# A change to a kernel

A Trainium2 kernel in Tile for eight cores. Each change is traced through the code before it is run; then its result is given, and at the end why.

## The inputs

From the reference program:

~~~python
kernel_name = 'mk_conv_preact_d1_conv_nhwc768_r2_8650c2'
_drawn_inputs = setup_float32
def setup_float32(seed: int=0):
    np.random.seed(seed)
    _w = jnp.asarray
    def _rec_inputs():
        import jax
        import jax.numpy as jnp
        _gk = jax.random.key(0)
        x = -0.0002221 + 1 * jax.random.normal(jax.random.fold_in(_gk, 1), (8, 32, 32, 384), jnp.float32)
        return x
    x = _rec_inputs()
    def _L0_conv_setup():
        import jax, jax.numpy as jnp
        import numpy as np
        DIM = 384
        NUM_BLOCKS = 4
        BLOCK = DIM // NUM_BLOCKS
        SCALE = 0.02
        def _block_mul(t, w):
            return jnp.einsum('...bd,bdk->...bk', t, w)
        key = jax.random.key(0)
        ks = jax.random.split(key, 7)
        x = jax.random.normal(ks[0], (8, 32, 32, DIM), dtype=jnp.float32)
        w1 = SCALE * jax.random.normal(ks[1], (2, NUM_BLOCKS, BLOCK, BLOCK), dtype=jnp.float32)
        b1 = SCALE * jax.random.normal(ks[2], (2, NUM_BLOCKS, BLOCK), dtype=jnp.float32)
        w2 = SCALE * jax.random.normal(ks[3], (2, NUM_BLOCKS, BLOCK, BLOCK), dtype=jnp.float32)
        b2 = SCALE * jax.random.normal(ks[4], (2, NUM_BLOCKS, BLOCK), dtype=jnp.float32)
        lim = 1.0 / np.sqrt(DIM)
        bias_w = jax.random.uniform(ks[5], (DIM, DIM), minval=-lim, maxval=lim, dtype=jnp.float32)
        bias_b = jax.random.uniform(ks[6], (DIM,), minval=-lim, maxval=lim, dtype=jnp.float32)
        return {'x': x, 'w1': w1, 'b1': b1, 'w2': w2, 'b2': b2, 'bias_w': bias_w, 'bias_b': bias_b}
    _L0_conv_all = _L0_conv_setup()
    _L0_conv_in = {k: v for k, v in _L0_conv_all.items() if k in ('w1', 'b1', 'w2', 'b2', 'bias_w', 'bias_b')}
    del _L0_conv_all
    return {'x': x, 'L0_conv_w1': _L0_conv_in['w1'], 'L0_conv_b1': _L0_conv_in['b1'], 'L0_conv_w2': _L0_conv_in['w2'], 'L0_conv_b2': _L0_conv_in['b2'], 'L0_conv_bias_w': _L0_conv_in['bias_w'], 'L0_conv_bias_b': _L0_conv_in['bias_b']}
def setup_float32(seed=0):
    import zlib
    import numpy as np
    out = dict(_drawn_inputs(seed))
    spreads = {}
    factors = {'L0_conv_b1': 8.0}
    for name, (base, spread) in spreads.items():
        noise = np.random.default_rng([zlib.crc32(name.encode()), seed]).standard_normal(out[name].shape)
        drawn = base * np.exp(spread * noise) if base else spread * noise
        out[name] = jnp.asarray(drawn.astype(out[name].dtype))
    for name, factor in factors.items():
        out[name] = (out[name] * factor).astype(out[name].dtype)
    return out
def setup_inputs():
    return {k: jnp.asarray(v).astype(jnp.bfloat16) for k, v in setup_float32(0).items()}
~~~

## The kernel

This version passes the check below.

~~~python
import numpy as np
import ml_dtypes
from concourse import mybir, bass
from concourse.libnrt import PhysicalAddress, get_dma_mask_from_physical, logical_to_physical_core_id
BF = mybir.dt.bfloat16
F32 = mybir.dt.float32
AF = mybir.ActivationFunctionType
ALU = mybir.AluOpType
def input_shard_spec():
    return {"x": (("core_a", "core_b", "hbm"), None, None, None)}
def _tables():
    th = 2 * np.pi / 32
    n = np.arange(32)
    D = np.zeros((4, 32, 16, 4, 2))
    for h4 in range(4):
        for k in range(16):
            D[h4, :, k, h4, 0] = np.cos(th * k * n)
            D[h4, :, k, h4, 1] = -np.sin(th * k * n)
        D[h4, :, 0, h4, 1] = np.cos(np.pi * n)
    D = D.reshape(128, 128)
    I = np.eye(128)
    C = np.cos(th * np.outer(n, n))
    S = np.sin(th * np.outer(n, n))
    G3 = np.zeros((2, 32, 2, 2, 2, 32))
    for k in range(2):
        G3[k, :, 0, 0, k] = C / 32
        G3[k, :, 0, 1, k] = -S / 32
        G3[k, :, 1, 0, k] = S / 32
        G3[k, :, 1, 1, k] = C / 32
    G32 = np.tile(G3[0][:, :, :, 0].reshape(32, 128), (4, 1))
    G3 = G3.reshape(2, 8, 4, 256).transpose(1, 0, 2, 3)
    G3 = np.tile(G3.reshape(64, 256), (2, 1))
    C5 = C.reshape(32, 4, 2, 4) / 32
    S5 = S.reshape(32, 4, 2, 4) / 32
    HA = np.zeros((2, 2, 32, 2, 2, 4, 2, 2, 4, 2))
    for k in range(2):
        for w in range(2):
            HA[k, w, :, k, 0, :, :, w, :, 0] = C5
            HA[k, w, :, k, 1, :, :, w, :, 0] = -S5
            HA[k, w, :, k, 0, :, :, w, :, 1] = S5
            HA[k, w, :, k, 1, :, :, w, :, 1] = C5
    H0 = HA[:, :, :, 0].copy()
    H0[0, 0, :, :, :, :, 0, :, 1] = 0
    HA = HA.reshape(128, 512)
    H0 = H0.reshape(128, 256)
    H16 = np.zeros((128, 4, 2, 2, 4, 2))
    H16[0:32, :, :, 0, :, 1] = C5
    H16[32:64, :, :, 0, :, 1] = -S5
    H16[65, :, :, 0, :, 0] = 1.0
    H16 = H16.reshape(128, 128)
    W7 = np.zeros((4, 2, 2, 4, 2, 2, 2, 4, 32))
    for p in range(8):
        for kk in range(2):
            kw = 2 * p + kk
            re = (1.0 if kw == 0 else 2.0) * np.cos(th * kw * n)
            im = np.cos(np.pi * n) if kw == 0 else -2.0 * np.sin(th * kw * n)
            for h4 in range(4):
                for e in range(2):
                    W7[p % 4, e, kk, h4, 0, p // 4, e, h4] = re
                    W7[p % 4, e, kk, h4, 1, p // 4, e, h4] = im
    W7 = W7.reshape(128, 512)
    WB = np.zeros((128, 4, 32))
    kw = np.arange(1, 16)[:, None]
    WB[66, 0] = 1.0 + 2.0 * np.cos(th * kw * n).sum(0) + np.cos(np.pi * n)
    WB[64, 0] = WB[67, 0] = -2.0 * np.sin(th * kw * n).sum(0)
    WB = WB.reshape(128, 128)
    g = np.arange(96) // 12
    A = (g[:, None] == g[None, :]) / 12288.0
    bf = lambda a: np.ascontiguousarray(a).astype(ml_dtypes.bfloat16)
    return (bf(np.concatenate([D, I], 1)),
            bf(np.concatenate([G3, G32], 1)),
            bf(np.concatenate([HA, H0, H16, WB, W7], 1)), A.astype(np.float32))
def kernel(tc, ins, outs):
    nc = tc.nc
    x = ins["x"]
    out = outs[0]
    tA, tB, tC, tM = _tables()
    dA = nc.inline_tensor(tA, name="tab_a")
    dB = nc.inline_tensor(tB, name="tab_b")
    dC = nc.inline_tensor(tC, name="tab_c")
    dM = nc.inline_tensor(tM, name="tab_m")
    xv = x.rearrange("b h w c -> (b h w) c").rearrange("(t p) c -> p t c", p=128)
    ov = out.rearrange("b h w c -> (b h w) c").rearrange("(r t p) c -> r p t c", p=128, r=8)
    E = mybir.EngineType
    with tc.sbuf_pool(name="sb", bufs=1) as pool:
        xs = pool.tile([128, 8, 384], BF, name="xs")
        ta = pool.tile([128, 256], BF, name="ta")
        tb = pool.tile([128, 384], BF, name="tb")
        tcc = pool.tile([128, 1536], BF, name="tcc")
        mm = pool.tile([96, 96], F32, name="mm")
        xsq = pool.tile([128, 8, 384], BF, name="xsq")
        w1c = pool.tile([96, 4, 2, 2, 96], BF, name="w1c")
        w2i = pool.tile([128, 3, 96], BF, name="w2i")
        w2n = pool.tile([96, 2, 4, 96], BF, name="w2n")
        w4 = pool.tile([128, 2, 2, 3, 96], BF, name="w4")
        bwn = pool.tile([128, 3, 384], BF, name="bwn")
        b2c = pool.tile([96, 4], BF, name="b2c")
        scr = pool.tile([128, 2], F32, name="scr")
        eps = pool.tile([128, 1], F32, name="eps")
        ones = pool.tile([128, 1], BF, name="ones")
        wrm = pool.tile([128, 512], BF, name="wrm")
        T24 = pool.tile([128, 4, 96], BF, name="T24")
        gat = pool.tile([128, 8, 8, 384], BF, name="gat")
        osb = pool.tile([128, 8, 384], BF, name="osb")
        Dm = ta[:, 0:128]
        Id = ta[:, 128:256]
        G3 = tb[:, 0:256].rearrange("p (i n) -> p i n", i=2)
        G32 = tb[:, 256:384].rearrange("p (i n) -> p i n", i=2)
        HA = tcc[:, 0:512].rearrange("p (k i t m) -> p k i t m", k=2, i=2, t=4)
        H0 = tcc[:, 512:768].rearrange("p (i t m) -> p i t m", i=2, t=4)
        H16 = tcc[:, 768:896].rearrange("p (t m) -> p t m", t=4)
        WB = tcc[:, 896:1024]
        W7 = tcc[:, 1024:1536].rearrange("p (q e m) -> p q e m", q=2, e=2)
        nc.vector.memset(wrm[:], 0.0)
        nc.vector.memset(scr[:], 1.0)
        nc.vector.memset(eps[:], 1e-5)
        nc.vector.memset(ones[:], 1.0)
        nc.gpsimd.memset(T24[:], 0.0)
        Y = pool.tile([97, 4, 1024], BF, name="Y")
        Yz = pool.tile([96, 4, 128], BF, name="Yz")
        Y16 = pool.tile([97, 4, 32], BF, name="Y16")
        Yr = Y[0:96].rearrange("p j (a g w h r) -> p j a g w h r", a=8, g=8, w=2, h=4)
        YW = Y[0:96].rearrange("p j (a g e) -> p (j a) g e", a=8, g=8)
        w1s = pool.tile([97, 4, 2, 192], BF, name="w1s")
        w1, w2, b1, b2 = (ins["L0_conv_" + n] for n in ("w1", "w2", "b1", "b2"))
        w2v = w2.rearrange("r b (i j) k -> (b i) r j k", j=3)
        T24f = T24[:].rearrange("p b k -> p (b k)")
        nc.sync.dma_start(out=ta[:], in_=dA[:, :])
        nc.scalar.dma_start(out=xs[:, 0:2], in_=xv[:, 0:2])
        nc.sync.dma_start(out=xs[:, 2:4], in_=xv[:, 2:4])
        nc.scalar.dma_start(out=xs[:, 4:6], in_=xv[:, 4:6])
        nc.sync.dma_start(out=xs[:, 6:8], in_=xv[:, 6:8])
        nc.sync.dma_start(out=w2n[:], in_=w2.rearrange("r b d k -> d r b k"))
        nc.sync.dma_start(out=mm[:], in_=dM[:, :])
        for r in range(2):
            nc.sync.dma_start(out=w1c[:, :, 0, 1 - r], in_=w1[1 - r].rearrange("b d k -> d b k"))
        nc.sync.dma_start(out=w1c[:, :, 1, 1], in_=w1[0].rearrange("b d k -> d b k"))
        nc.sync.dma_start(out=bwn[:], in_=ins["L0_conv_bias_w"].rearrange("(s p) c -> p s c", p=128))
        nc.sync.dma_start(out=w4[:, 0, 0], in_=w2v[:, 0])
        nc.sync.dma_start(out=w2i[:], in_=w2v[:, 1])
        for r in range(2):
            nc.sync.dma_start(out=w1s[96:97, :, 0, 96 * r:96 * r + 96], in_=b1[r:r + 1])
        nc.sync.dma_start(out=tb[:], in_=dB[:, :])
        nc.sync.dma_start(out=tcc[:], in_=dC[:, :])
        nc.sync.dma_start(out=b2c[:], in_=b2[0].rearrange("b k -> k b"))
        nc.sync.dma_start(out=T24f[67:68], in_=b2[1:2].rearrange("r b k -> r (b k)"))
        nc.sync.dma_start(out=T24f[66:67], in_=b2[0:1].rearrange("r b k -> r (b k)"))
        nc.sync.dma_start(out=T24f[65:66], in_=ins["L0_conv_bias_b"].rearrange("(o c) -> o c", o=1))
        nc.scalar.activation(out=scr[:, 1:2], in_=scr[:, 0:1], func=AF.Sqrt)
        nc.vector.memset(Y[96:97], 0.0)
        nc.vector.memset(Y[96:97].rearrange("p j (a g w h r) -> p j a g w h r", a=8, g=8, w=2, h=4)[:, :, :, 0, :, 0, 0], 32.0)
        nc.vector.memset(Y16[96:97], 0.0)
        nc.vector.memset(Y16[96:97, :, 0:1], 32.0)
        w2T = pool.tile([96, 2, 4, 96], BF, name="w2T")
        bwS = pool.tile([96, 4, 384], BF, name="bwS")
        P = [pool.tile([128, 2, 2, 4, 96], BF, name=f"P{g}") for g in range(2)]
        P4 = pool.tile([128, 2, 96], BF, name="P4")
        R = [pool.tile([128, 3, 2, 4, 32], BF, name=f"R{t}") for t in range(4)]
        R4 = pool.tile([128, 3, 2, 32], BF, name="R4")
        T2 = [pool.tile([128, 2, 2, 4, 96], BF, name=f"T2{g}") for g in range(2)]
        U = [pool.tile([128, 2, 384], BF, name=f"U{t}") for t in range(4)]
        dcs = pool.tile([96, 4, 32], F32, name="dcs")
        st = pool.tile([96, 8], F32, name="st")
        nm32 = pool.tile([96, 4], F32, name="nm32")
        m2 = pool.tile([96, 4], F32, name="m2")
        nv = pool.tile([96, 4], F32, name="nv")
        sd = pool.tile([96, 4], F32, name="sd")
        rs = pool.tile([96, 4], F32, name="rs")
        rs32 = pool.tile([96, 4], F32, name="rs32")
        mms = nc.tensor.matmul
        v, s = nc.vector, nc.scalar
        TT = [(0, 1), (2, 3)]
        with tc.manual_schedule(engines={E.PE, E.Activation, E.DVE, E.Pool}):
            def evac(dst, src, eng):
                if eng == 0:
                    s.copy(out=dst, in_=src)
                else:
                    v.tensor_copy(out=dst, in_=src)
            pA = tc.psum_pool(name="pA", bufs=1)
            p1 = tc.psum_pool(name="p1", bufs=1, side="right")
            pool_of = {"a": pA.__enter__()}
            pp = p1.__enter__()
            turn = {"a": 0, "b": 0}
            def ps(tag):
                turn[tag] ^= 1
                return pool_of[tag].tile([128, 2, 512], F32, name="ps" + tag, tag=f"{tag}{1 - turn[tag]}")
            spt = ps("a")
            sp = spt[:, 0]
            for i in range(5):
                mms(spt[:, 1], wrm[:, 0:128], wrm[:], start=True, stop=True)
            mms(sp[0:96, 0:4], wrm[:, 0:96], wrm[:, 0:4], start=True, stop=False)
            pt = [None] * 8
            def D(t):
                if t == 4:
                    pt4 = ps("a")
                    pt[t] = pt4[:, 0]
                else:
                    pt[t] = pp.tile([128, 512], F32, name="pt", tag=f"pt{(0, 1, 2, 3, 0, 0, 1, 2)[t]}")
                for b in range(4):
                    mms(pt[t][0:96, b * 128:(b + 1) * 128], xs[:, t, 96 * b:96 * b + 96], Dm, start=True, stop=True)
            def sq(t, e):
                if e == 0:
                    s.activation(out=xsq[:, t], in_=xs[:, t], func=AF.Square)
                elif e == 1:
                    v.tensor_tensor(out=xsq[:, t], in0=xs[:, t], in1=xs[:, t], op=ALU.mult)
                else:
                    nc.gpsimd.tensor_tensor(out=xsq[:, t], in0=xs[:, t], in1=xs[:, t], op=ALU.mult)
            def sqm(t, stop=False):
                for b in range(4):
                    mms(sp[0:96, b:b + 1], xsq[:, t, 96 * b:96 * b + 96], ones[:], start=False, stop=(stop and b == 3))
            def dc(t, e):
                evac(dcs[:, :, 4 * t:4 * t + 4], pt[t][0:96].rearrange("p (b n) -> p b n", b=4)[:, :, 0:8:2], e)
            def ev(t, e):
                evac(YW[:, :, t], pt[t][0:96].rearrange("p (a e) -> p a e", e=16), e)
            sq(0, 2)
            sq(1, 1)
            D(0)
            sq(2, 2)
            dc(0, 0)
            ev(0, 0)
            D(1)
            sq(3, 1)
            dc(1, 1)
            ev(1, 1)
            D(2)
            sq(4, 2)
            dc(2, 0)
            ev(2, 0)
            D(3)
            sq(5, 1)
            dc(3, 1)
            ev(3, 1)
            D(4)
            sq(6, 0)
            dc(4, 0)
            ev(4, 0)
            D(5)
            sq(7, 1)
            dc(5, 1)
            D(6)
            D(7)
            dc(6, 0)
            ev(6, 0)
            dc(7, 1)
            v.tensor_reduce(out=st[:, 0:4], in_=dcs[:], axis=mybir.AxisListType.X, op=ALU.add)
            turn["a"] = 1
            pw = ps("a")
            for t in (0, 1, 2, 3, 5, 4, 6, 7):
                sqm(t, t == 7)
            mn = pp.tile([128, 512], F32, name="pt", tag="pt3")
            mms(mn[0:96, 0:4], mm[:], st[:, 0:4], start=True, stop=True)
            fill = pp.tile([128, 512], F32, name="pt", tag="pt1")
            for w in (512, 256):
                mms(fill[:, 0:w], wrm[:, 0:128], wrm[:, 0:w], start=True, stop=True)
            ev(7, 0)
            s.copy(out=st[:, 4:8], in_=sp[0:96, 0:4])
            ev(5, 1)
            v.tensor_scalar(out=nm32[:], in0=mn[0:96, 0:4], scalar1=-32.0, scalar2=None, op0=ALU.mult)
            v.scalar_tensor_tensor(out=m2[:], in0=nm32[:], scalar=-1.0 / 32, in1=mn[0:96, 0:4], op0=ALU.mult, op1=ALU.mult)
            mms(sp[0:96, 12:16], mm[:], st[:, 4:8], start=True, stop=True)
            for r in (1, 0):
                for b in range(4):
                    mms(pw[0:96, r, b * 96:(b + 1) * 96], w2n[:, r, b], Id[0:96, 0:96], start=True, stop=True)
            nc.gpsimd.tensor_scalar(out=w1c[:, :, 1, 0], in0=w1c[:, :, 0, 1], scalar1=-1.0, scalar2=None, op0=ALU.mult)
            nc.gpsimd.tensor_copy(out=Yz[:], in_=Y[0:96, :, 1:256:2])
            nc.gpsimd.memset(Yz[:].rearrange("p j (a g w h) -> p j a g w h", a=2, g=8, w=2)[:, :, 0, :, 0, :], 0.0)
            pb = [pp.tile([128, 512], F32, name="pt", tag=f"pt{(3, 1, 2, 0)[b]}") for b in range(4)]
            for b in range(4):
                for sc in range(3):
                    mms(pb[b][0:96, sc * 128:(sc + 1) * 128], bwn[:, sc, 96 * b:96 * b + 96], Id, start=True, stop=True)
            for i in range(4):
                mms(pb[i % 4][:, 384:512], wrm[:, 0:128], wrm[:, 0:128], start=True, stop=True)
            v.tensor_tensor(out=nv[:], in0=sp[0:96, 12:16], in1=m2[:], op=ALU.subtract)
            s.activation(out=sd[:], in_=nv[:], func=AF.Sqrt, bias=eps[0:96])
            s.copy(out=w2T[:, 1], in_=pw[0:96, 1, 0:384].rearrange("p (b k) -> p b k", b=4))
            s.copy(out=w2T[:, 0], in_=pw[0:96, 0, 0:384].rearrange("p (b k) -> p b k", b=4))
            v.reciprocal(out=rs[:], in_=sd[:])
            for b in range(4):
                v.tensor_scalar(out=w1s[0:96, b].rearrange("p i k -> p (i k)"),
                                in0=w1c[:, b].rearrange("p i r k -> p (i r k)"), scalar1=rs[:, b:b + 1],
                                scalar2=None, op0=ALU.mult)
                if b == 0:
                    v.tensor_scalar(out=rs32[:], in0=rs[:], scalar1=1.0 / 32, scalar2=None, op0=ALU.mult)
            for b in range(4):
                if b == 3:
                    v.tensor_scalar(out=bwS[:, b], in0=pb[b][0:96, 0:384], scalar1=rs32[:, b:b + 1], scalar2=None,
                                    op0=ALU.mult)
                else:
                    s.mul(out=bwS[:, b], in_=pb[b][0:96, 0:384], mul=rs32[:, b:b + 1])
            p1.__exit__(None, None, None)
            p2 = tc.psum_pool(name="p2", bufs=1, side="right")
            pool_of["b"] = p2.__enter__()
            for b in range(4):
                nc.gpsimd.tensor_scalar(out=Yr[:, b, 0, :, 0, :, 0], in0=Yr[:, b, 0, :, 0, :, 0], scalar1=nm32[:, b:b + 1],
                                        scalar2=None, op0=ALU.add)
            nc.gpsimd.tensor_copy(out=Y16[0:96].rearrange("p j (g h) -> p j g h", g=8), in_=Yr[:, :, 0, :, 0, :, 1])
            nc.gpsimd.tensor_scalar(out=w4[:, 1, 0], in0=w2i[:], scalar1=-1.0, scalar2=None, op0=ALU.mult)
            def W2(pr, r, js):
                for i, j in enumerate(js):
                    for b in range(4):
                        mms(pr[32 * b:32 * b + 32, i, 384:480], w2T[:, r[i], b, j:j + 94:3], w2n[:, 1, b],
                            start=True, stop=True)
            def S2(g):
                pr = [ps("ab"[g]), ps("ab"[g])]
                if g == 0:
                    W2(pr[0], (1, 1), (0, 1))
                else:
                    W2(pr[0], (0, 0), (0, 1))
                    W2(pr[1], (0, 1), (2, 2))
                for b in range(4):
                    for i, t in reversed(list(enumerate(TT[g]))):
                        o = pr[b // 2][:, b % 2, 192 * i:192 * i + 192]
                        mms(o, Y[:, b, 256 * t:256 * t + 256:2], w1s[:, b, 0], start=True, stop=False)
                        mms(o, Yz[:, b] if t == 0 else Y[0:96, b, 256 * t + 1:256 * t + 256:2], w1s[0:96, b, 1],
                            start=False, stop=True)
                    if g == 0 and b == 3:
                        for r in range(2):
                            for c in range(4):
                                lo, hi = 32 * c, 32 * c + 32
                                mms(pr[1][lo:hi, r, 384:480], Y16[:, c], w1s[:, c, 0, 96 * r:96 * r + 96], start=True, stop=True,
                                    tile_position=(0, lo))
                    if b % 2:
                        k = b // 2
                        evac(P[g][:, :, :, 2 * k:2 * k + 2].rearrange("p t r b k -> p b (t r) k"),
                             pr[k][:, :, 0:384].rearrange("p b (a k) -> p b a k", a=4), k)
                if g == 0:
                    evac(P4[:], pr[1][:, :, 384:480], 1)
                    s.mul(out=w4[:, 1, 1, 0:2], in_=pr[0][:, :, 384:480], mul=-1.0)
                    nc.gpsimd.tensor_tensor(out=w4[:, 1, 1, 0:2], in0=w4[:, 1, 1, 0:2], in1=w4[:, 0, 0, 0:2], op=ALU.add)
                else:
                    s.copy(out=w4[:, 0, 1, 0:2], in_=pr[0][:, :, 384:480])
                    v.tensor_copy(out=w4[:, 0, 1, 2], in_=pr[1][:, 0, 384:480])
                    v.scalar_tensor_tensor(out=w4[:, 1, 1, 2], in0=pr[1][:, 1, 384:480], scalar=-1.0, in1=w4[:, 0, 0, 2],
                                           op0=ALU.mult, op1=ALU.add)
            def S3(g):
                pr = [ps("ab"[g]), ps("ab"[g])]
                if g == 1:
                    for j in range(3):
                        for ri in range(2):
                            for b in range(4):
                                lo, hi = 32 * b, 32 * b + 32
                                o = pr[0][lo:hi, j // 2, 384 + 64 * (j % 2):448 + 64 * (j % 2)]
                                mms(o, P4[lo:hi, ri, j:j + 94:3],
                                    G32[lo:hi, ri],
                                    start=(ri == 0), stop=(ri == 1), tile_position=(lo, lo))
                if g == 0:
                    for b in range(4):
                        o = pr[b // 2][64:65, b % 2, 384:480]
                        mms(o, b2c[:, b:b + 1], w2n[:, 1, b], start=True, stop=True)
                for i in range(2):
                    for j in range(3):
                        for ri in range(2):
                            for k in range(2):
                                lo, hi = 64 * k, 64 * k + 64
                                mms(pr[i][:, k, j * 128:(j + 1) * 128],
                                    P[g][lo:hi, i, ri].rearrange("p b k -> p (b k)")[:, j:j + 382:3], G3[lo:hi, ri],
                                    start=(ri == 0), stop=(ri == 1), tile_position=(lo, 0))
                if g == 1:
                    s.activation(out=R4[:, 0:2].rearrange("p j r n -> p (j r n)"), in_=pr[0][:, 0, 384:512], func=AF.Relu)
                    s.activation(out=R4[:, 2].rearrange("p r n -> p (r n)"), in_=pr[0][:, 1, 384:448], func=AF.Relu)
                for i, t in enumerate(TT[g]):
                    src = pr[i][:, :, 0:384].rearrange("p k (a n) -> p k a n", a=6)
                    dst = R[t][:].rearrange("p j r (k w) n -> p k (j r) (w n)", k=2)
                    if i == 0:
                        s.activation(out=dst, in_=src, func=AF.Relu)
                    else:
                        v.tensor_scalar(out=dst, in0=src, scalar1=0.0, scalar2=None, op0=ALU.max)
                if g == 0:
                    for k in range(2):
                        evac(T24[64:65, 2 * k:2 * k + 2], pr[k][64:65, :, 384:480], k)
            def S4(g):
                pr = [ps("ab"[g]), ps("ab"[g])]
                for i, t in enumerate(TT[g]):
                    for j in range(3):
                        for ri in range(2):
                            for b in range(4):
                                lo, hi = 32 * b, 32 * b + 32
                                mms(pr[b // 2][:, b % 2, 192 * i:192 * i + 192], R[t][lo:hi, j, ri].rearrange("p g k -> p (g k)"),
                                    w4[lo:hi, ri, :, j], start=(j == 0 and ri == 0), stop=(j == 2 and ri == 1),
                                    tile_position=(lo, 0))
                if g == 0:
                    for r in range(2):
                        for j in range(3):
                            for ri in range(2):
                                for b in range(4):
                                    lo, hi = 32 * b, 32 * b + 32
                                    mms(pr[b // 2][32 * r:32 * r + 32, b % 2, 384:480], R4[lo:hi, j, ri],
                                        w4[lo:hi, ri, r, j], start=(j == 0 and ri == 0),
                                        stop=(j == 2 and ri == 1), tile_position=(lo, 32 * r))
                for k in range(2):
                    evac(T2[g][:, :, :, 2 * k:2 * k + 2].rearrange("p t r b k -> p b (t r) k"),
                         pr[k][:, :, 0:384].rearrange("p b (a k) -> p b a k", a=4), k)
                if g == 0:
                    for k in range(2):
                        evac(T24[0:64, 2 * k:2 * k + 2], pr[k][0:64, :, 384:480], k)
            S2(0)
            S2(1)
            S3(0)
            S3(1)
            S4(0)
            S4(1)
            pA.__exit__(None, None, None)
            p3 = tc.psum_pool(name="p3", bufs=1)
            pu = p3.__enter__()
            up = {}
            def bias(TP, q):
                u = up[TP, q] = pu.tile([128, 512], F32, name="pu", tag=f"u{2 * (TP % 2) + q}")
                for b in range(4):
                    for i in range(4):
                        o = 128 * (4 * q + i) + 32 * TP
                        mms(u[32 * i:32 * i + 32, 0:384], Y[0:96, b, o:o + 32], bwS[:, b], start=(b == 0), stop=False,
                            tile_position=(0, 32 * i))
            def S5(TP, q):
                u = up[TP, q]
                if q == 0:
                    mms(u[0:32, 0:384], H16[:, TP], T24f, start=False, stop=False, tile_position=(0, 0))
                for ri in range(2):
                    for i in range(4):
                        p = 4 * q + i
                        t, k = p // 2, p % 2
                        g = 0 if t in TT[0] else 1
                        mms(u[32 * i:32 * i + 32, 0:384], H0[:, ri, TP] if p == 0 else HA[:, k, ri, TP],
                            T2[g][:, TT[g].index(t), ri].rearrange("p b k -> p (b k)"),
                            start=False, stop=(ri == 1), tile_position=(0, 32 * i))
                evac(U[TP][:, q], u[:, 0:384], q)
            def S7(TP):
                po = ps("b")
                for e in range(2):
                    if TP == 0 and e == 0:
                        mms(po[:, e, 0:384], WB, T24f, start=True, stop=False)
                    for q in range(2):
                        mms(po[:, e, 0:384], W7[:, q, e], U[TP][:, q], start=(q == 0 and TP + e > 0), stop=(q == 1))
                for e in range(2):
                    v.tensor_tensor(out=osb[:, 2 * TP + e], in0=po[:, e, 0:384], in1=xs[:, 2 * TP + e, 0:384], op=ALU.add)
            bias(0, 0)
            S5(0, 0)
            bias(0, 1)
            S5(0, 1)
            for TP in range(4):
                if TP < 3:
                    bias(TP + 1, 0)
                S7(TP)
                if TP < 3:
                    S5(TP + 1, 0)
                    bias(TP + 1, 1)
                    S5(TP + 1, 1)
            p3.__exit__(None, None, None)
            p2.__exit__(None, None, None)
        with tc.collective(replica_groups=[list(range(8))], shared_outs=[gat[:]], sems=8) as cc:
            for arm in tc.SwitchCoreId([E.Pool, E.SP]):
                rank = arm.logical % 8
                node = arm.node_id_4
                phys = lambda lg: logical_to_physical_core_id(lg, node, trn_type="TRN2")
                root = phys(arm.logical - rank)
                if rank:
                    dst = PhysicalAddress.from_phys(root, node_id=node)
                    mask = get_dma_mask_from_physical(arm.pa.phys, root)
                    for T in range(8):
                        cc.remote_dma(gat[:, T, rank], osb[:, T], remote_sem=cc.sems[T],
                                      pid=dst.pnc, routing_id=dst.rid, dma_engine_mask=mask)
                else:
                    cc.wait_entry_barrier(synchronizes=[gat[:]])
                    inc = sum(bin(get_dma_mask_from_physical(phys(arm.logical + r), root)).count("1") for r in range(1, 8))
                    for T in range(8):
                        nc.sync.dma_start(out=ov[0][:, T], in_=osb[:, T])
                        if T % 2:
                            for T1 in (T - 1, T):
                                cc.wait_inc(cc.sems[T1], inc, acquire=[gat[:, T1]])
                                nc.sync.dma_start(out=ov[1:8, :, T1].rearrange("r p c -> p r c"), in_=gat[:, T1, 1:8])
~~~

## The check

Each version is built for the chip and then run in the instruction-level simulator with its race detector on. The run must end, and the outputs must be finite and agree with the reference within bounds. A version can fail by a data race, a semaphore race, a deadlock, NaN or inf, wrong values, a read of memory that it has not written, or a refusal by the build. The simulator fills memory that was never written with NaN and refuses most reads of bytes that still belong to an earlier tile. Tile gives a tile its slot at its first write; tiles of one tag take their slots in the order in which the code first writes them, while other ready work may be reordered; a deadlock over slots is found when the kernel is built.

## Change 1, to the kernel above

~~~diff
--- before.py
+++ after.py
@@ -125,9 +125,9 @@
         w1, w2, b1, b2 = (ins["L0_conv_" + n] for n in ("w1", "w2", "b1", "b2"))
         w2v = w2.rearrange("r b (i j) k -> (b i) r j k", j=3)
         T24f = T24[:].rearrange("p b k -> p (b k)")
+        nc.sync.dma_start(out=xs[:, 0:2], in_=xv[:, 0:2])
+        nc.scalar.dma_start(out=xs[:, 2:4], in_=xv[:, 2:4])
         nc.sync.dma_start(out=ta[:], in_=dA[:, :])
-        nc.scalar.dma_start(out=xs[:, 0:2], in_=xv[:, 0:2])
-        nc.sync.dma_start(out=xs[:, 2:4], in_=xv[:, 2:4])
         nc.scalar.dma_start(out=xs[:, 4:6], in_=xv[:, 4:6])
         nc.sync.dma_start(out=xs[:, 6:8], in_=xv[:, 6:8])
         nc.sync.dma_start(out=w2n[:], in_=w2.rearrange("r b d k -> d r b k"))
@@ -378,21 +378,9 @@
                                 mms(pr[b // 2][:, b % 2, 192 * i:192 * i + 192], R[t][lo:hi, j, ri].rearrange("p g k -> p (g k)"),
                                     w4[lo:hi, ri, :, j], start=(j == 0 and ri == 0), stop=(j == 2 and ri == 1),
                                     tile_position=(lo, 0))
-                if g == 0:
-                    for r in range(2):
-                        for j in range(3):
-                            for ri in range(2):
-                                for b in range(4):
-                                    lo, hi = 32 * b, 32 * b + 32
-                                    mms(pr[b // 2][32 * r:32 * r + 32, b % 2, 384:480], R4[lo:hi, j, ri],
-                                        w4[lo:hi, ri, r, j], start=(j == 0 and ri == 0),
-                                        stop=(j == 2 and ri == 1), tile_position=(lo, 32 * r))
                 for k in range(2):
                     evac(T2[g][:, :, :, 2 * k:2 * k + 2].rearrange("p t r b k -> p b (t r) k"),
                          pr[k][:, :, 0:384].rearrange("p b (a k) -> p b a k", a=4), k)
-                if g == 0:
-                    for k in range(2):
-                        evac(T24[0:64, 2 * k:2 * k + 2], pr[k][0:64, :, 384:480], k)
             S2(0)
             S2(1)
             S3(0)
@@ -410,6 +398,16 @@
                         o = 128 * (4 * q + i) + 32 * TP
                         mms(u[32 * i:32 * i + 32, 0:384], Y[0:96, b, o:o + 32], bwS[:, b], start=(b == 0), stop=False,
                             tile_position=(0, 32 * i))
+            def S4k():
+                u = pu.tile([128, 512], F32, name="pu", tag="u3")
+                for j in range(3):
+                    for ri in range(2):
+                        for r in range(2):
+                            for b in range(4):
+                                lo, hi = 32 * b, 32 * b + 32
+                                mms(u[32 * r:32 * r + 32, 96 * b:96 * b + 96], R4[lo:hi, j, ri], w4[lo:hi, ri, r, j],
+                                    start=(j == 0 and ri == 0), stop=(j == 2 and ri == 1), tile_position=(lo, 32 * r))
+                s.copy(out=T24f[0:64], in_=u[0:64, 0:384])
             def S5(TP, q):
                 u = up[TP, q]
                 if q == 0:
@@ -425,22 +423,25 @@
                 evac(U[TP][:, q], u[:, 0:384], q)
             def S7(TP):
                 po = ps("b")
-                for e in range(2):
-                    if TP == 0 and e == 0:
-                        mms(po[:, e, 0:384], WB, T24f, start=True, stop=False)
-                    for q in range(2):
+                if TP == 0:
+                    mms(po[:, 0, 0:384], WB, T24f, start=True, stop=False)
+                for q in range(2):
+                    for e in range(2):
                         mms(po[:, e, 0:384], W7[:, q, e], U[TP][:, q], start=(q == 0 and TP + e > 0), stop=(q == 1))
                 for e in range(2):
                     v.tensor_tensor(out=osb[:, 2 * TP + e], in0=po[:, e, 0:384], in1=xs[:, 2 * TP + e, 0:384], op=ALU.add)
             bias(0, 0)
+            S4k()
+            bias(0, 1)
             S5(0, 0)
-            bias(0, 1)
             S5(0, 1)
             for TP in range(4):
-                if TP < 3:
+                if 0 < TP < 3:
                     bias(TP + 1, 0)
                 S7(TP)
                 if TP < 3:
+                    if TP == 0:
+                        bias(1, 0)
                     S5(TP + 1, 0)
                     bias(TP + 1, 1)
                     S5(TP + 1, 1)
~~~

### Trace

1. Inventory of the hunks.
 - Hunk 1 reorders loads: `xs[:, 0:2]` moves to the sync queue ahead of `ta`, and `xs[:, 2:4]` moves to the scalar queue.
 - Hunk 2 removes from `S4(0)` the R4 × w4 matmuls, which wrote columns 384:480 of the two "a" tiles, and the two evacuations into `T24[0:64]`.
 - Hunk 3 adds `S4k()`: one `pu` tile, tag `u3`, written at columns 96b:96b+96 on partitions 32r:32r+32, then one ScalarE copy into `T24f[0:64]`.
 - Hunk 4 swaps the q and e loops in `S7`. It also calls `S4k()` after `bias(0, 0)`, moves `bias(0, 1)` ahead of `S5(0, 0)`, and for TP=0 moves `bias(1, 0)` behind `S7(0)`.

2. Loads. Each slice of `xs` is still written once: 0:2, 2:4, 4:6 and 6:8. The first readers are `sq(0, 2)`, `sq(1, 1)` and `D(0)`, and `D(0)` also needs `ta`. Tile draws these waits from the accesses themselves, so another queue changes only arrival times. Sync and scalar are both legal issuers for a plain copy. This hunk is harmless.

3. Does anything read `T24f[0:64]` before `S4k` writes it?
 - The readers are `mms(u[0:32, 0:384], H16[:, TP], T24f, ...)` in `S5(TP, 0)` and `WB, T24f` in `S7(0)`.
 - The calls run `bias(0,0)`, `S4k()`, `bias(0,1)`, `S5(0,0)`, so the write precedes both in the code.
 - Rows 64 to 127 keep their memset, their DMAs and the row 64 copy in `S3(0)`.
 - The copy has 64 partitions by 384 columns on both sides, with columns in the old b-major order. The dataflow holds.

4. Operands of `S4k`. `R4` is filled in `S3(1)` for j=0,1 and j=2. `w4[:, 0, 0]` is loaded; `w4[:, 1, 0]` and both `w4[:, :, 1]` halves are written in or before `S2`. For b=3, r=1, j=2 the operands are `R4[96:128, 2, ri]`, shape 32 by 32, and `w4[96:128, ri, 1, 2]`, shape 32 by 96. The output is `u[32:64, 288:384]`, with tile position (96, 32). This matches the start partitions, so the instruction itself is legal.

5. Slots.
 - The "b" tags hold two tiles of two banks each, 4 banks in all. `p3` has u0, u1, u2 and u3, one bank each, so the total is 8.
 - First writes are u0 (`bias(0,0)`), u3 (`S4k`), u1 (`bias(0,1)`), u2 (`bias(1,0)`), then u3 again for `bias(1,1)`.
 - That second u3 must wait for the ScalarE copy, which comes earlier in ScalarE's order and needs only the `S4k` matmuls. The PE needs nothing later to reach it, so there is no cycle.
 - u2 returns at `bias(3,0)` after `S5(1,0)` has evacuated it.

6. `S7` swap.
 - For TP=0 the order is WB on e=0 with start, then q=0,e=0 without start, q=0,e=1 with start (`TP + e > 0`), and both for q=1 with stop.
 - e=0 and e=1 are separate 2 KiB banks because `po` is [128, 2, 512] F32. The groups may interleave without clearing each other.
 - For TP=3 both e start at q=0. Each tile receives its full sum.

7. The banks of `S4k`. `u` is [128, 512] F32, exactly one bank, and all four b share it. Which row tiles write there? For r=0, j=0, ri=0:
 - b=0: rows 0:32, tile (0, 0), output `u[0:32, 0:96]`.
 - b=1: rows 32:64, tile (32, 0), output `u[0:32, 96:192]`.
 - b=2: tile (64, 0), output `u[0:32, 192:288]`.
 - b=3: tile (96, 0), output `u[0:32, 288:384]`.

 Four different row tiles therefore write one bank × quadrant back to back, and r=1 does the same in partitions 32:64. There are 48 such matmuls over j, ri, r and b.

8. Does the removed code do that? It wrote `pr[b // 2][32 * r:..., b % 2, 384:480]`. Thus b=0 and b=1 had banks 0 and 1 of `pr[0]`, and b=2 and b=3 had the banks of `pr[1]`: one row tile per bank. The remaining `S4` matmuls still use that layout, and `S3` gives each 64-row k its own bank. In the P4 block of `S3(1)`, row tile lo writes quadrant lo, so quadrants differ. The new function alone merges row tiles.

9. Is there a line that orders them? All are PE instructions writing one tile, and no wait or other engine stands between b=0 and b=1. Matmuls keep queue order, but packed row tiles run concurrently. The Trainium skill's PSUM page states that different row tiles may not access one bank at the same time, that software must keep them apart, and that on trn2 such writes into one bank × quadrant raise the collision error. Queue order therefore does not close this. Disjoint columns do not help either, because the conflict is by bank × quadrant. The finding is a PSUM bank conflict.

10. A second question on the same lines: do the written bits survive? `start=(j == 0 and ri == 0)` fires for b=0, 1, 2 and 3 before any group continues. By the same skill page, a start clears the bits of the whole bank over the quadrant. After b=3 starts, only columns 288:384 keep their bits set. At j=0, ri=1 the matmuls for b=0, 1 and 2 find clear bits and overwrite, losing their first of six terms. From j=1 on the bits are set and sums grow. So 288 of the 384 columns of `T24f[0:64]` lack one term, which flows through `H16` into the kw=16 part. This is finite and certain on every schedule. Its size is modest beside the residual `xs`, since one term of one frequency column in w is lost, and the bound is not printed.

11. Ranking. No NaN and no unwritten read follows: `u[0:64, 0:384]` is fully written before the copy, and semaphores are generated. Two faults remain in `S4k`. The lost terms are certain, but perhaps within bounds. The unordered row-tile writes occur for every group of four matmuls, and a race detector meets them while the kernel runs. Forecast: a bank conflict among the PE writes to `u3` is reported first, with wrong values as the close alternative should the detector not treat row tiles as concurrent.

Verdict before the run: it fails with a data race (chance of passing: 9 in 100).

### Result

The version failed with a data race.

~~~text
concourse.bass_interp.WorkerRaceCondition: Worker process crashed during simulation: 1 (exit code 1), 2 (exit code 1), 3 (exit code 1), 4 (exit code 1), 5 (exit code 1), 6 (exit code 1), 7 (exit code 1), 8 (exit code 1)
Worker 1 raised bass_rust.PsumBankConflict: PSUM bank conflict (core 0): PE WRITE(pu_643) and the earlier PE WRITE(pu_643) both use PSUM bank 1, partitions 0-31, and nothing orders them: the earlier instruction is PE instruction #700 and engine PE is only synchronized with PE instructions through #570. PSUM collision: two Tensor Engine matmuls from different row tiles (stationary operands at SBUF partitions 0 and 32, tiling mode 32x32) write the same PSUM bank quadrant (partitions 0-31 and 0-31) without ordering. The PE array runs different row tiles of one tiling mode concurrently; on trn2 th [cut]
Prior Instruction I-644 :  PE Matmult out=[dt.float32@pu_643_set:[[512, 32], [1, 96]]] in=[dt.bfloat16@w4_106_set:[[1152, 32], [1, 96]], dt.bfloat16@R4_160_set:[[192, 32], [1, 32]]] start_tensor_calc=True stop_tensor_calc=False tile_size=(32, 32) tile_position=(0, 0) ldweights=False  layer=timed_kernel
Current Instruction I-645 :  PE Matmult out=[dt.float32@pu_643_set+96:[[512, 32], [1, 96]]] in=[dt.bfloat16@w4_106_set+36864:[[1152, 32], [1, 96]], dt.bfloat16@R4_160_set+6144:[[192, 32], [1, 32]]] start_tensor_calc=True stop_tensor_calc=False tile_size=(32, 32) tile_position=(32, 0) ldweights=False  layer=timed_kernel
Prior Instruction Traceback:
File "kernel.py", line 434, in kernel
S4k()
File "kernel.py", line 408, in S4k
mms(u[32 * r:32 * r + 32, 96 * b:96 * b + 96], R4[lo:hi, j, ri], w4[lo:hi, ri, r, j],
~~~

## Trying a fix

Steps 7 and 9 found this: instructions I-644 and I-645 are b=0 and b=1 of `S4k`, row tiles (0, 0) and (32, 0), both writing `pu_643` in PSUM bank 1, partitions 0-31. Giving each b its own bank also removes the lost terms of step 10.

~~~diff
--- before.py
+++ after.py
@@ -400,5 +400,5 @@
                             tile_position=(0, 32 * i))
             def S4k():
-                u = pu.tile([128, 512], F32, name="pu", tag="u3")
+                pr = [ps("b"), ps("b")]
                 for j in range(3):
                     for ri in range(2):
@@ -406,7 +406,8 @@
                             for b in range(4):
                                 lo, hi = 32 * b, 32 * b + 32
-                                mms(u[32 * r:32 * r + 32, 96 * b:96 * b + 96], R4[lo:hi, j, ri], w4[lo:hi, ri, r, j],
+                                mms(pr[b // 2][32 * r:32 * r + 32, b % 2, 0:96], R4[lo:hi, j, ri], w4[lo:hi, ri, r, j],
                                     start=(j == 0 and ri == 0), stop=(j == 2 and ri == 1), tile_position=(lo, 32 * r))
-                s.copy(out=T24f[0:64], in_=u[0:64, 0:384])
+                for k in range(2):
+                    evac(T24[0:64, 2 * k:2 * k + 2], pr[k][0:64, :, 0:96], k)
             def S5(TP, q):
                 u = up[TP, q]
~~~

The two "b" tiles supply four banks, one per row tile, and r=0 and r=1 start in different quadrants, so no start clears another group. The total stays at 8 banks, and two `ps("b")` calls leave `turn` as it was. `S4k` waits for the evacuations of `S4(1)`, and `S7(0)` for those of `S4k`; both come earlier in the code, so no cycle appears. The remaining risk is a fault elsewhere that the first one hid, which looks small. Chance of passing: 90 in 100.

The patched version passed the check.

The run confirms that four banks for the four row tiles pass the check; the patched version was not run on a chip. The patch cures the fault and keeps `S4k` behind `bias(0, 0)`. It gives up the single tile and the single copy, and `S4k` now shares the "b" slots with `S4(1)` and `S7(0)`. The load and `S7` hunks passed along with it, but no run tested either alone.

## Why change 1 failed

The Trainium skill's PSUM page gives the rule that decides the case: different row tiles may not write one bank × quadrant together, and software must order them. Before the change, `pr[b // 2]` with index `b % 2` gave each row tile its own bank.

A chip would be harmed: the same page measures error 1004 for such writes at four or more fp32 columns, and these are 96 wide.

The trace in hindsight. Steps 7, 8 and 9 decided it: four row tiles in one bank and quadrant, where the removed code had one per bank, with queue order no protection.

Step 11's doubt whether the detector treats row tiles as concurrent is settled: it does.

Step 10's second fault, the lost terms, follows from the code and the PSUM page, but no run showed it, since the first fault ended the run.

To carry over. When row-tiled matmuls are moved into a smaller PSUM tile, list bank and quadrant per row tile: disjoint columns neither order the writes nor keep one group's start from clearing another group's bits.
